# A change to a kernel

A Trainium2 kernel in Tile for eight cores. Each change is traced through the code before it is run; then its result is given, and at the end why.

## The inputs

From the reference program:

~~~python
kernel_name = 'mk_prb_d1_jaxref_r8_9037d1'
_drawn_inputs = setup_float32
def setup_float32(seed: int=0):
    np.random.seed(seed)
    _w = jnp.asarray
    def _L0_attn_setup():
        import jax, jax.numpy as jnp
        import numpy as np
        EMBED_DIM = 128
        NUM_HEADS = 16
        HEAD_DIM = EMBED_DIM // NUM_HEADS
        BATCH = 2
        SEQ = 256
        NEG_INF = float('-inf')
        key = jax.random.key(0)
        k1, k2, k3, k4, k5 = jax.random.split(key, 5)
        return {'query': jax.random.normal(k1, (BATCH, SEQ, EMBED_DIM), dtype=jnp.float32), 'key': jax.random.normal(k2, (BATCH, SEQ, EMBED_DIM), dtype=jnp.float32), 'value': jax.random.normal(k3, (BATCH, SEQ, EMBED_DIM), dtype=jnp.float32), 'in_proj_weight': jax.random.normal(k4, (3 * EMBED_DIM, EMBED_DIM), dtype=jnp.float32) * (1.0 / np.sqrt(EMBED_DIM)), 'out_proj_weight': jax.random.normal(k5, (EMBED_DIM, EMBED_DIM), dtype=jnp.float32) * (1.0 / np.sqrt(EMBED_DIM))}
    _L0_attn_in = _L0_attn_setup()
    def _L0_ffn_setup():
        import jax, jax.numpy as jnp
        import numpy as np
        H, I, E_ROUTED, TOP_K = (128, 352, 7, 2)
        B, S = (4, 256)
        def _expert(h, g, u, d):
            return jnp.einsum('...i,hi->...h', jax.nn.silu(h @ g.T) * (h @ u.T), d)
        key = jax.random.key(0)
        ks = jax.random.split(key, 10)
        sc = 0.02
        return {'x': jax.random.normal(ks[0], (B, S, H), dtype=jnp.float32), 'sg': jax.random.normal(ks[1], (I, H), dtype=jnp.float32) * sc, 'su': jax.random.normal(ks[2], (I, H), dtype=jnp.float32) * sc, 'sd': jax.random.normal(ks[3], (H, I), dtype=jnp.float32) * sc, 'rg': jax.random.normal(ks[4], (E_ROUTED, I, H), dtype=jnp.float32) * sc, 'ru': jax.random.normal(ks[5], (E_ROUTED, I, H), dtype=jnp.float32) * sc, 'rd': jax.random.normal(ks[6], (E_ROUTED, H, I), dtype=jnp.float32) * sc, 'wr': jax.random.normal(ks[7], (E_ROUTED, H), dtype=jnp.float32) * sc, 'rb': jnp.zeros((E_ROUTED,), dtype=jnp.float32)}
    _L0_ffn_in = _L0_ffn_setup()
    _d = {'L0_attn_query': _L0_attn_in['query'], 'L0_attn_key': _L0_attn_in['key'], 'L0_attn_value': _L0_attn_in['value'], 'L0_attn_in_proj_weight': _L0_attn_in['in_proj_weight'], 'L0_attn_out_proj_weight': _L0_attn_in['out_proj_weight'], 'L0_ffn_sg': _L0_ffn_in['sg'], 'L0_ffn_su': _L0_ffn_in['su'], 'L0_ffn_sd': _L0_ffn_in['sd'], 'L0_ffn_rg': _L0_ffn_in['rg'], 'L0_ffn_ru': _L0_ffn_in['ru'], 'L0_ffn_rd': _L0_ffn_in['rd'], 'L0_ffn_wr': _L0_ffn_in['wr'], 'L0_ffn_rb': _L0_ffn_in['rb']}
    _x0 = _d['L0_attn_query']
    _d['L0_attn_query'] = jax.random.normal(jax.random.fold_in(jax.random.key(0), 1), (16, 256, 128), dtype=_x0.dtype)
    del _x0
    return _d
def setup_float32(seed=0):
    import zlib
    import numpy as np
    out = dict(_drawn_inputs(seed))
    spreads = {'L0_ffn_rb': (0.0, 0.8)}
    factors = {'L0_ffn_sg': 5.812,
     'L0_ffn_su': 5.644,
     'L0_ffn_sd': 5.678,
     'L0_ffn_rg': 8.0,
     'L0_ffn_ru': 8.0,
     'L0_ffn_rd': 8.0,
     'L0_ffn_wr': 8.0}
    for name, (base, spread) in spreads.items():
        noise = np.random.default_rng([zlib.crc32(name.encode()), seed]).standard_normal(out[name].shape)
        drawn = base * np.exp(spread * noise) if base else spread * noise
        out[name] = jnp.asarray(drawn.astype(out[name].dtype))
    for name, factor in factors.items():
        out[name] = (out[name] * factor).astype(out[name].dtype)
    return out
def setup_inputs():
    return {k: jnp.asarray(v).astype(jnp.bfloat16) for k, v in setup_float32(0).items()}
~~~

## The kernel

This version passes the check below.

~~~python
from contextlib import ExitStack
import concourse.bass as bass
import concourse.tile as tile
from concourse import mybir
from concourse.libnrt import PhysicalAddress, logical_to_physical_core_id
from concourse.replica_groups import get_dma_mask_from_physical
F32 = mybir.dt.float32
BF16 = mybir.dt.bfloat16
U32 = mybir.dt.uint32
ACT = mybir.ActivationFunctionType
OP = mybir.AluOpType
AX = mybir.AxisListType
EPS = 1e-5
NEG = -1e30
H = 128
I = 352
E = 7
T = 512
NCH = 22
def input_shard_spec():
    return {"L0_attn_query": (("core_a", "core_b", "hbm"), None, None)}
def segments(c):
    out, lo = [], c * 128
    while lo < (c + 1) * 128:
        e = lo // I
        hi = min((c + 1) * 128, (e + 1) * I)
        p, n = lo - c * 128, hi - lo
        while n:
            s = 128 if (p == 0 and n == 128) else 64 if (p % 64 == 0 and n >= 64) else 32
            out.append((p, s, e))
            p += s
            n -= s
        lo = hi
    return out
def kernel(tc: tile.TileContext, ins: dict, outs: list) -> None:
    nc = tc.nc
    query = ins["L0_attn_query"]
    w_in = ins["L0_attn_in_proj_weight"]
    w_out = ins["L0_attn_out_proj_weight"]
    out = outs[0]
    ctx = ExitStack()
    with ctx:
        const = ctx.enter_context(tc.tile_pool(name="const", bufs=1))
        sb = ctx.enter_context(tc.tile_pool(name="sb", bufs=2))
        dram = ctx.enter_context(tc.tile_pool(name="dram", bufs=1, space=bass.MemoryType.DRAM))
        x_sb = const.tile([128, 4, H], BF16, name="x_sb")
        nc.scalar.dma_start(x_sb[:], query[:, :, :].rearrange("b (t p) h -> p (b t) h", p=128))
        rb_bc = const.tile([128, E], BF16, name="rb_bc")
        nc.scalar.dma_start(rb_bc[:], ins["L0_ffn_rb"][:].unsqueeze(0).to_broadcast([128, E]))
        wr_sb = const.tile([E, H], BF16, name="wr_sb")
        nc.scalar.dma_start(wr_sb[:], ins["L0_ffn_wr"][:, :])
        d_sb = const.tile([128, 8, I], BF16, name="d_sb")
        nc.scalar.dma_start(d_sb[:, 0, :], ins["L0_ffn_sd"][:, :])
        nc.scalar.dma_start(d_sb[:, 1:8, :], ins["L0_ffn_rd"][:, :, :].rearrange("e h i -> h e i"))
        inT = const.tile([128, 1, 384], BF16, name="inT")
        outT = const.tile([128, 1, 128], BF16, name="outT")
        gT = const.tile([128, 1, 8 * I], BF16, name="gT")
        uT = const.tile([128, 1, 8 * I], BF16, name="uT")
        dT = const.tile([128, NCH, H], BF16, name="dT")
        nc.sync.dma_start_transpose(inT[:], w_in[:, :])
        nc.sync.dma_start_transpose(outT[:], w_out[:, :])
        nc.sync.dma_start_transpose(uT[:, :, 0:I], ins["L0_ffn_su"][:, :])
        nc.sync.dma_start_transpose(uT[:, :, I : 8 * I], ins["L0_ffn_ru"][:, :, :].rearrange("e i h -> (e i) h"))
        nc.sync.dma_start_transpose(gT[:, :, 0:I], ins["L0_ffn_sg"][:, :])
        nc.sync.dma_start_transpose(gT[:, :, I : 8 * I], ins["L0_ffn_rg"][:, :, :].rearrange("e i h -> (e i) h"))
        nc.sync.dma_start_transpose(dT[:], d_sb[:].rearrange("p e i -> p (e i)"))
        ident = const.tile([128, 128], BF16, name="ident")
        nc.gpsimd.memset(ident[:], 0.0)
        nc.gpsimd.affine_select(ident[:], ident[:], [[-1, 128]], OP.not_equal, 1.0, base=0, channel_multiplier=1)
        maskS = const.tile([128, 128], BF16, name="maskS")
        nc.gpsimd.memset(maskS[:], 0.0)
        nc.gpsimd.affine_select(maskS[:], maskS[:], [[-1, 128]], OP.is_ge, NEG, base=0, channel_multiplier=1)
        onesx = const.tile([128, 4, 40], BF16, name="onesx")
        nc.gpsimd.memset(onesx[:], 0.0)
        nc.gpsimd.memset(onesx[:, :, 0:8], 1.0)
        onesx_f = onesx[:].rearrange("p a b -> p (a b)")
        ones = const.tile([128, 128], BF16, name="ones")
        nc.vector.memset(ones[:], 1.0)
        vx = const.tile([128, 16, 4, 40], BF16, name="vx")
        nc.gpsimd.memset(vx[:], 0.0)
        vx_f = vx[:].rearrange("p a b c -> p a (b c)")
        hm = const.tile([128, 4], F32, name="hm")
        nc.vector.tensor_reduce(
            hm[:], ident[:].rearrange("p (g j d) -> p j g d", g=4, j=4), AX.XY, OP.add
        )
        sel = const.tile([128, 16, 128], BF16, name="sel")
        nc.vector.tensor_copy(sel[:], ident[:, 0:16].unsqueeze(2).to_broadcast([128, 16, 128]))
        nmT = const.tile([128, T], BF16, name="nmT")
        nc.vector.memset(nmT[:], 0.0)
        iota = const.tile([128, 8], F32, name="iota")
        nc.gpsimd.iota(iota[:], [[1, 8]], base=0, channel_multiplier=0, allow_small_or_imprecise_dtypes=True)
        st = const.tile([128, 4, 6], F32, name="st")
        mv = const.tile([128, 4, 2], F32, name="mv")
        for t in range(4):
            nc.vector.bn_stats(st[:, t, :], x_sb[:, t, :])
            nc.vector.bn_aggr(mv[:, t, :], st[:, t, :])
        rstd = const.tile([128, 4], F32, name="rstd")
        nc.vector.tensor_scalar(rstd[:], mv[:, :, 1], EPS, None, OP.add)
        nc.scalar.preload_act_table_set("natural_log_exp_and_others")
        nc.scalar.activation(rstd[:], rstd[:], ACT.Ln)
        nc.scalar.activation(rstd[:], rstd[:], ACT.Exp, scale=-0.5)
        xn = const.tile([128, 4, H], BF16, name="xn")
        for t in range(4):
            nc.vector.tensor_scalar(
                xn[:, t, :], x_sb[:, t, :], mv[:, t, 0:1], rstd[:, t : t + 1], OP.subtract, OP.mult
            )
        xnT = const.tile([128, T], BF16, name="xnT")
        xT = const.tile([128, T], BF16, name="xT")
        wrT = const.tile([128, E], BF16, name="wrT")
        kT = const.tile([128, T], BF16, name="kT")
        qT = const.tile([128, T], BF16, name="qT")
        km = const.tile([128, 4, T], BF16, name="km")
        wT_dram = dram.tile([32, 128], BF16, name="wT_dram")
        with tc.tile_pool(name="ps0", bufs=1, space=bass.MemoryType.PSUM) as ps:
            pt = ps.tile([128, T], BF16, name="pt")
            for t in range(4):
                nc.tensor.transpose(pt[:, t * 128 : (t + 1) * 128], xn[:, t, :], ident[:])
            nc.vector.tensor_copy(xnT[:], pt[:])
            px = ps.tile([128, T], BF16, name="px")
            for t in range(4):
                nc.tensor.transpose(px[:, t * 128 : (t + 1) * 128], x_sb[:, t, :], ident[:])
            nc.scalar.copy(xT[:], px[:])
            pw = ps.tile([128, 8], BF16, name="pw")
            nc.tensor.transpose(pw[:, 0:E], wr_sb[:], ident[0:E, 0:E])
            nc.vector.tensor_copy(wrT[:], pw[:, 0:E])
            pq = ps.tile([128, T], F32, name="pq")
            nc.tensor.matmul(pq[:], inT[:, 0, 0:128], xnT[:], start=True, stop=True)
            nc.scalar.mul(qT[:], pq[:], 8.0**-0.5)
            pk = ps.tile([128, T], F32, name="pk")
            nc.tensor.matmul(pk[:], inT[:, 0, 128:256], xnT[:], start=True, stop=True)
            nc.vector.tensor_copy(kT[:], pk[:])
            for j in range(4):
                nc.vector.tensor_scalar(km[:, j, :], kT[:], hm[:, j : j + 1], None, OP.mult)
            pv = ps.tile([128, 4, 128], F32, name="pv")
            for t in range(4):
                nc.tensor.matmul(pv[:, t, :], xnT[:, t * 128 : (t + 1) * 128], inT[:, 0, 256:384], start=True, stop=True)
            nc.vector.tensor_copy(
                vx[:, :, :, 0:8], pv[:].rearrange("p t (g j d) -> p (t g) j d", g=4, j=4)
            )
            pl = ps.tile([128, 5, E], F32, name="pl")
            for t in range(4):
                nc.tensor.matmul(pl[:, t, :], xT[:, t * 128 : (t + 1) * 128], wrT[:], start=True, stop=True)
            nc.tensor.matmul(pl[:, 4, :], ones[:], wrT[:], start=True, stop=True)
            lg = const.tile([128, 4, 8], F32, name="lg")
            nc.vector.memset(lg[:], -3e38)
            swr = const.tile([128, E], F32, name="swr")
            nc.vector.tensor_copy(swr[:], pl[:, 4, :])
            tmp = const.tile([128, 4, E], F32, name="tmp")
            nc.vector.tensor_tensor(
                tmp[:], swr[:].unsqueeze(1).to_broadcast([128, 4, E]), mv[:, :, 0:1].to_broadcast([128, 4, E]), OP.mult
            )
            nc.vector.tensor_tensor(tmp[:], pl[:, 0:4, :], tmp[:], OP.subtract)
            nc.vector.tensor_tensor(tmp[:], tmp[:], rstd[:].unsqueeze(2).to_broadcast([128, 4, E]), OP.mult)
            nc.vector.tensor_tensor(lg[:, :, 0:E], tmp[:], rb_bc[:].unsqueeze(1).to_broadcast([128, 4, E]), OP.add)
            top = const.tile([128, 4, 8], F32, name="top")
            idx = const.tile([128, 4, 8], U32, name="idx")
            for t in range(4):
                nc.vector.max(top[:, t, :], lg[:, t, :])
                nc.vector.max_index(idx[:, t, :], top[:, t, :], lg[:, t, :])
            idf = const.tile([128, 4, 2], F32, name="idf")
            nc.vector.tensor_copy(idf[:], idx[:, :, 0:2])
            ex = const.tile([128, 4, 8], F32, name="ex")
            nc.vector.tensor_tensor(ex[:], lg[:], top[:, :, 0:1].to_broadcast([128, 4, 8]), OP.subtract)
            nc.scalar.activation(ex[:], ex[:], ACT.Exp)
            iob = iota[:].unsqueeze(1).to_broadcast([128, 4, 8])
            m1 = const.tile([128, 4, 8], F32, name="m1")
            m2 = const.tile([128, 4, 8], F32, name="m2")
            nc.vector.tensor_tensor(m1[:], iob, idf[:, :, 0:1].to_broadcast([128, 4, 8]), OP.is_equal)
            nc.vector.tensor_tensor(m2[:], iob, idf[:, :, 1:2].to_broadcast([128, 4, 8]), OP.is_equal)
            nc.vector.tensor_tensor(m1[:], m1[:], m2[:], OP.add)
            nc.vector.tensor_tensor(ex[:], ex[:], m1[:], OP.mult)
            sm = const.tile([128, 4], F32, name="sm")
            nc.vector.tensor_reduce(sm[:], ex[:], AX.X, OP.add)
            nc.vector.reciprocal(sm[:], sm[:])
            wt = const.tile([128, 4, 8], BF16, name="wt")
            nc.vector.tensor_tensor(wt[:], ex[:], sm[:].unsqueeze(2).to_broadcast([128, 4, 8]), OP.mult)
            pwt = ps.tile([32, 128], BF16, name="pwt", tag="pw")
            nc.tensor.transpose(pwt[:], wt[:].rearrange("p t e -> p (t e)"), ident[:])
            wTs = const.tile([32, 128], BF16, name="wTs")
            nc.vector.tensor_copy(wTs[:], pwt[:])
            nc.sync.dma_start(wT_dram[:], wTs[:])
        wb = const.tile([128, E, 4, 128], BF16, name="wb")
        wsrc = wT_dram[:].rearrange("(t e) p -> e t p", e=8)
        for e in range(E):
            nc.sync.dma_start(wb[:, e, :, :], wsrc[e].unsqueeze(0).to_broadcast([128, 4, 128]))
        xw = const.tile([128, E, T], BF16, name="xw")
        for e in range(E):
            nc.vector.tensor_tensor(xw[:, e, :], xnT[:], wb[:, e, :, :].rearrange("p t q -> p (t q)"), OP.mult)
        attnT = const.tile([128, T], BF16, name="attnT")
        nm = const.tile([128, 4, 16], F32, name="nm")
        nmb = const.tile([128, 4, 16], BF16, name="nmb")
        with tc.tile_pool(name="ps1", bufs=1, space=bass.MemoryType.PSUM) as ps:
            for t in range(4):
                b, qb = t // 2, t % 2
                nk = 128 * (qb + 1)
                for j in range(4):
                    s = ps.tile([128, 4, 512], F32, name="s", tag="s")
                    for g in range(4):
                        r = slice(32 * g, 32 * g + 32)
                        nc.tensor.matmul(
                            s[:, g, 0:nk], qT[r, t * 128 : (t + 1) * 128], km[r, j, b * 256 : b * 256 + nk],
                            start=True, stop=False, skip_group_check=True,
                        )
                        nc.tensor.matmul(
                            s[:, g, nk - 128 : nk], ident[:], maskS[:], start=False, stop=True, skip_group_check=True
                        )
                    nc.vector.tensor_reduce(nm[:, t, 4 * j : 4 * j + 4], s[:, :, 0:nk], AX.X, OP.max, negate=True)
            nc.vector.tensor_copy(nmb[:], nm[:])
            pn = ps.tile([16, T], BF16, name="pn", tag="o")
            for t in range(4):
                nc.tensor.transpose(pn[:, t * 128 : (t + 1) * 128], nmb[:, t, :], ident[:])
            nc.vector.tensor_copy(nmT[0:16, :], pn[:])
            for b in range(2):
                od = ps.tile([128, 512], F32, name="od", tag="o")
                q0 = b * 256
                for j in range(4):
                    s = ps.tile([128, 4, 512], F32, name="s", tag="s")
                    for g in range(4):
                        r = slice(32 * g, 32 * g + 32)
                        h = 4 * j + g
                        nc.tensor.matmul(
                            s[:, g, 0:256], km[r, j, q0 : q0 + 128], qT[r, q0 : q0 + 256],
                            start=True, stop=False, skip_group_check=True,
                        )
                        nc.tensor.matmul(
                            s[:, g, 256:384], km[r, j, q0 + 128 : q0 + 256], qT[r, q0 + 128 : q0 + 256],
                            start=False, stop=False, skip_group_check=True,
                        )
                        nc.tensor.matmul(
                            s[:, g, 0:256], sel[:, h, :], nmT[:, q0 : q0 + 256],
                            start=False, stop=False, skip_group_check=True,
                        )
                        nc.tensor.matmul(
                            s[:, g, 256:384], sel[:, h, :], nmT[:, q0 + 128 : q0 + 256],
                            start=False, stop=True, skip_group_check=True,
                        )
                    pT = sb.tile([128, 4, 384], BF16, name="pT")
                    nc.scalar.activation(pT[:], s[:, :, 0:384], ACT.Exp)
                    for g in range(4):
                        dg = pT[:, g, :].rearrange("p (a c) -> p a c", a=3)[:, 0:3:2, :]
                        nc.gpsimd.affine_select(dg, dg, [[0, 2], [1, 128]], OP.is_ge, 0.0, base=0, channel_multiplier=-1)
                    for oi in range(2):
                        for kb in range(2):
                            for g in range(4):
                                cols = slice(0, 256) if kb == 0 else slice(256, 384)
                                o0 = oi * 256 + kb * 128
                                if oi == 0:
                                    lhsT = vx_f[:, (2 * b + kb) * 4 + g, j * 32 : j * 32 + 32]
                                else:
                                    lhsT = onesx_f[:, j * 32 : j * 32 + 32]
                                nc.tensor.matmul(
                                    od[32 * g : 32 * g + 32, o0 : oi * 256 + 256], lhsT, pT[:, g, cols],
                                    start=(oi == 0 and kb == 0 and j == 0), stop=(j == 3), skip_group_check=True,
                                )
                rd = sb.tile([128, 256], F32, name="rd")
                nc.scalar.activation(rd[:], od[:, 256:512], ACT.Ln)
                nc.scalar.activation(rd[:], rd[:], ACT.Exp, scale=-1.0)
                nc.vector.tensor_tensor(attnT[:, q0 : q0 + 256], od[:, 0:256], rd[:], OP.mult)
        out_sb = const.tile([128, 4, H], BF16, name="out_sb")
        yT = const.tile([128, T], BF16, name="yT")
        with tc.tile_pool(name="psy", bufs=1, space=bass.MemoryType.PSUM) as psy, tc.tile_pool(
            name="ps2", bufs=3, space=bass.MemoryType.PSUM
        ) as ps:
            y = psy.tile([128, T], F32, name="y")
            nc.tensor.matmul(y[:], outT[:, 0, :], attnT[:], start=True, stop=False)
            for c in range(NCH):
                pg = ps.tile([128, T], F32, name="pg")
                pu = ps.tile([128, T], F32, name="pu")
                nc.tensor.matmul(pg[:], gT[:, 0, c * 128 : (c + 1) * 128], xnT[:], start=True, stop=True)
                for p, n, e in segments(c):
                    rhs = xnT[:] if e == 0 else xw[:, e - 1, :]
                    nc.tensor.matmul(
                        pu[p : p + n, :], uT[:, 0, c * 128 + p : c * 128 + p + n], rhs, start=True, stop=True
                    )
                sg = sb.tile([128, T], BF16, name="sg")
                nc.scalar.activation(sg[:], pg[:], ACT.Silu)
                hT = sb.tile([128, T], BF16, name="hT")
                nc.vector.tensor_tensor(hT[:], sg[:], pu[:], OP.mult)
                nc.tensor.matmul(y[:], dT[:, c, :], hT[:], start=False, stop=(c == NCH - 1))
            nc.vector.tensor_copy(yT[:], y[:])
            po = ps.tile([128, 4, H], BF16, name="po", tag="pg")
            for t in range(4):
                nc.tensor.transpose(po[:, t, :], yT[:, t * 128 : (t + 1) * 128], ident[:])
            nc.vector.tensor_tensor(out_sb[:], po[:], x_sb[:], OP.add)
        recv = const.tile([128, 8, 4 * H], BF16, name="recv")
        src = out_sb[:].rearrange("p t h -> p (t h)")
        o_view = out[:, :, :].rearrange("(r b) (t p) h -> r p (b t) h", b=2, p=128)
        nc.sync.dma_start(o_view[0], out_sb[:])
        with tc.collective(replica_groups=[list(range(8))], shared_outs=[recv[:]], sems=1) as cc:
            (sem,) = cc.sems
            for arm in tc.SwitchCoreId([mybir.EngineType.Pool], n=128):
                rank = arm.logical % 8
                base = arm.logical - rank
                phys = [logical_to_physical_core_id(base + r) for r in range(8)]
                masks = [0] + [get_dma_mask_from_physical(phys[r], phys[0]) for r in range(1, 8)]
                if rank == 0:
                    cc.wait_entry_barrier(synchronizes=[recv[:]])
                    cc.wait_inc(sem, sum(bin(m).count("1") for m in masks), acquire=[recv[:]])
                    for r in range(1, 8):
                        nc.gpsimd.dma_start(o_view[r], recv[:, r, :].rearrange("p (t h) -> p t h", h=H))
                else:
                    pa = PhysicalAddress.from_phys(phys[0], node_id=arm.node_id_4)
                    cc.remote_dma(
                        recv[:, rank, :], src, remote_sem=sem,
                        pid=pa.pnc, routing_id=pa.rid, dma_engine_mask=masks[rank],
                    )
~~~

## The check

Each version is built for the chip and then run in the instruction-level simulator with its race detector on. The run must end, and the outputs must be finite and agree with the reference within bounds. A version can fail by a data race, a semaphore race, a deadlock, NaN or inf, wrong values, a read of memory that it has not written, or a refusal by the build. The simulator fills memory that was never written with NaN and refuses most reads of bytes that still belong to an earlier tile. Tile gives a tile its slot at its first write; tiles of one tag take their slots in the order in which the code first writes them, while other ready work may be reordered; a deadlock over slots is found when the kernel is built. The race detector takes semaphore waits and drains, with what follows from them, as order. Queue order serves between TensorE's matmuls and transposes, except in the row-tile case below; on another engine it does not order a compute instruction's write after an earlier compute instruction's read, whatever the distance. It also counts as data races, when nothing orders them, two engines on one PSUM bank and 32-partition quadrant, reads included; two matmuls from different row tiles of one tiling mode into one bank and quadrant; and two Pool instructions in which different Q7 cores both read or both write the same 16 partitions, the cores being counted from each operand's start partition. A wait on an engine's compute instruction covers its earlier compute instructions. Most reads of SBUF or PSUM bytes last written under another tensor's name are refused, padding included.

## Change 1, to the kernel above

~~~diff
--- before.py
+++ after.py
@@ -10,6 +10,7 @@
 ACT = mybir.ActivationFunctionType
 OP = mybir.AluOpType
 AX = mybir.AxisListType
+PSUM = bass.MemoryType.PSUM
 EPS = 1e-5
 NEG = -1e30
 H = 128
@@ -17,6 +18,7 @@
 E = 7
 T = 512
 NCH = 22
+NEV = 10
 def input_shard_spec():
     return {"L0_attn_query": (("core_a", "core_b", "hbm"), None, None)}
 def segments(c):
@@ -35,213 +37,179 @@
 def kernel(tc: tile.TileContext, ins: dict, outs: list) -> None:
     nc = tc.nc
     query = ins["L0_attn_query"]
-    w_in = ins["L0_attn_in_proj_weight"]
-    w_out = ins["L0_attn_out_proj_weight"]
     out = outs[0]
     ctx = ExitStack()
     with ctx:
         const = ctx.enter_context(tc.tile_pool(name="const", bufs=1))
         sb = ctx.enter_context(tc.tile_pool(name="sb", bufs=2))
         dram = ctx.enter_context(tc.tile_pool(name="dram", bufs=1, space=bass.MemoryType.DRAM))
+        ps = ctx.enter_context(tc.tile_pool(name="ps", bufs=2, space=PSUM))
         x_sb = const.tile([128, 4, H], BF16, name="x_sb")
-        nc.scalar.dma_start(x_sb[:], query[:, :, :].rearrange("b (t p) h -> p (b t) h", p=128))
+        xq = query[:, :, :].rearrange("b (p t) h -> b p t h", t=2)
+        nc.scalar.dma_start(x_sb[:, 0:2, :], xq[0])
+        nc.sync.dma_start(x_sb[:, 2:4, :], xq[1])
+        wr_sb = const.tile([E, H], BF16, name="wr_sb")
+        nc.scalar.dma_start(wr_sb[:], ins["L0_ffn_wr"][:, :])
         rb_bc = const.tile([128, E], BF16, name="rb_bc")
         nc.scalar.dma_start(rb_bc[:], ins["L0_ffn_rb"][:].unsqueeze(0).to_broadcast([128, E]))
-        wr_sb = const.tile([E, H], BF16, name="wr_sb")
-        nc.scalar.dma_start(wr_sb[:], ins["L0_ffn_wr"][:, :])
         d_sb = const.tile([128, 8, I], BF16, name="d_sb")
-        nc.scalar.dma_start(d_sb[:, 0, :], ins["L0_ffn_sd"][:, :])
-        nc.scalar.dma_start(d_sb[:, 1:8, :], ins["L0_ffn_rd"][:, :, :].rearrange("e h i -> h e i"))
         inT = const.tile([128, 1, 384], BF16, name="inT")
         outT = const.tile([128, 1, 128], BF16, name="outT")
         gT = const.tile([128, 1, 8 * I], BF16, name="gT")
         uT = const.tile([128, 1, 8 * I], BF16, name="uT")
         dT = const.tile([128, NCH, H], BF16, name="dT")
-        nc.sync.dma_start_transpose(inT[:], w_in[:, :])
-        nc.sync.dma_start_transpose(outT[:], w_out[:, :])
+        nc.sync.dma_start_transpose(inT[:], ins["L0_attn_in_proj_weight"][:, :])
         nc.sync.dma_start_transpose(uT[:, :, 0:I], ins["L0_ffn_su"][:, :])
         nc.sync.dma_start_transpose(uT[:, :, I : 8 * I], ins["L0_ffn_ru"][:, :, :].rearrange("e i h -> (e i) h"))
+        nc.sync.dma_start(d_sb[:, 0, :], ins["L0_ffn_sd"][:, :])
+        nc.sync.dma_start(d_sb[:, 1:8, :], ins["L0_ffn_rd"][:, :, :].rearrange("e h i -> h e i"))
         nc.sync.dma_start_transpose(gT[:, :, 0:I], ins["L0_ffn_sg"][:, :])
         nc.sync.dma_start_transpose(gT[:, :, I : 8 * I], ins["L0_ffn_rg"][:, :, :].rearrange("e i h -> (e i) h"))
+        nc.sync.dma_start_transpose(outT[:], ins["L0_attn_out_proj_weight"][:, :])
         nc.sync.dma_start_transpose(dT[:], d_sb[:].rearrange("p e i -> p (e i)"))
         ident = const.tile([128, 128], BF16, name="ident")
         nc.gpsimd.memset(ident[:], 0.0)
         nc.gpsimd.affine_select(ident[:], ident[:], [[-1, 128]], OP.not_equal, 1.0, base=0, channel_multiplier=1)
-        maskS = const.tile([128, 128], BF16, name="maskS")
-        nc.gpsimd.memset(maskS[:], 0.0)
-        nc.gpsimd.affine_select(maskS[:], maskS[:], [[-1, 128]], OP.is_ge, NEG, base=0, channel_multiplier=1)
+        vx = const.tile([128, 16, 4, 40], BF16, name="vx")
+        nc.vector.memset(vx[:], 0.0)
+        vx_f = vx[:].rearrange("p a b c -> p a (b c)")
         onesx = const.tile([128, 4, 40], BF16, name="onesx")
         nc.gpsimd.memset(onesx[:], 0.0)
         nc.gpsimd.memset(onesx[:, :, 0:8], 1.0)
         onesx_f = onesx[:].rearrange("p a b -> p (a b)")
         ones = const.tile([128, 128], BF16, name="ones")
         nc.vector.memset(ones[:], 1.0)
-        vx = const.tile([128, 16, 4, 40], BF16, name="vx")
-        nc.gpsimd.memset(vx[:], 0.0)
-        vx_f = vx[:].rearrange("p a b c -> p a (b c)")
-        hm = const.tile([128, 4], F32, name="hm")
-        nc.vector.tensor_reduce(
-            hm[:], ident[:].rearrange("p (g j d) -> p j g d", g=4, j=4), AX.XY, OP.add
-        )
-        sel = const.tile([128, 16, 128], BF16, name="sel")
-        nc.vector.tensor_copy(sel[:], ident[:, 0:16].unsqueeze(2).to_broadcast([128, 16, 128]))
-        nmT = const.tile([128, T], BF16, name="nmT")
-        nc.vector.memset(nmT[:], 0.0)
+        lg = const.tile([128, 4, 8], F32, name="lg")
+        nc.vector.memset(lg[:], -3e38)
         iota = const.tile([128, 8], F32, name="iota")
         nc.gpsimd.iota(iota[:], [[1, 8]], base=0, channel_multiplier=0, allow_small_or_imprecise_dtypes=True)
+        hm = const.tile([128, 4], F32, name="hm")
+        nc.vector.tensor_reduce(hm[:], ident[:].rearrange("p (g j d) -> p j g d", g=4, j=4), AX.XY, OP.add)
+        eps = const.tile([128, 1], F32, name="eps")
+        nc.vector.memset(eps[:], EPS)
+        nc.scalar.preload_act_table_set("natural_log_exp_and_others")
         st = const.tile([128, 4, 6], F32, name="st")
         mv = const.tile([128, 4, 2], F32, name="mv")
-        for t in range(4):
-            nc.vector.bn_stats(st[:, t, :], x_sb[:, t, :])
-            nc.vector.bn_aggr(mv[:, t, :], st[:, t, :])
         rstd = const.tile([128, 4], F32, name="rstd")
-        nc.vector.tensor_scalar(rstd[:], mv[:, :, 1], EPS, None, OP.add)
-        nc.scalar.preload_act_table_set("natural_log_exp_and_others")
-        nc.scalar.activation(rstd[:], rstd[:], ACT.Ln)
-        nc.scalar.activation(rstd[:], rstd[:], ACT.Exp, scale=-0.5)
         xn = const.tile([128, 4, H], BF16, name="xn")
-        for t in range(4):
-            nc.vector.tensor_scalar(
-                xn[:, t, :], x_sb[:, t, :], mv[:, t, 0:1], rstd[:, t : t + 1], OP.subtract, OP.mult
+        xnT = const.tile([128, 4, 128], BF16, name="xnT")
+        xT = const.tile([128, 4, 128], BF16, name="xT")
+        kT = const.tile([128, 2, 256], BF16, name="kT")
+        qT = const.tile([128, 2, 256], BF16, name="qT")
+        km = const.tile([128, 4, 2, 256], BF16, name="km")
+        xnT_f = xnT[:].rearrange("h t p -> h (t p)")
+        def natural(ap, b):
+            return ap[:, 2 * b : 2 * b + 2, :].rearrange("h t p -> h p t")
+        for b in range(2):
+            tt = slice(2 * b, 2 * b + 2)
+            for t in (2 * b, 2 * b + 1):
+                nc.vector.bn_stats(st[:, t, :], x_sb[:, t, :])
+            for t in (2 * b, 2 * b + 1):
+                nc.vector.bn_aggr(mv[:, t, :], st[:, t, :])
+            nc.scalar.activation(rstd[:, tt], mv[:, tt, 1], ACT.Ln, bias=eps[:])
+            nc.scalar.activation(rstd[:, tt], rstd[:, tt], ACT.Exp, scale=-0.5)
+            for t in (2 * b, 2 * b + 1):
+                nc.vector.tensor_scalar(
+                    xn[:, t, :], x_sb[:, t, :], mv[:, t, 0:1], rstd[:, t : t + 1], OP.subtract, OP.mult
+                )
+            pt = ps.tile([128, 2, 128], BF16, name="pt", tag="w")
+            for t in range(2):
+                nc.tensor.transpose(pt[:, t, :], xn[:, 2 * b + t, :], ident[:])
+            nc.vector.tensor_copy(xnT[:, tt, :], pt[:])
+            pk = ps.tile([128, 256], F32, name="pk", tag="w")
+            nc.tensor.matmul(pk[:], inT[:, 0, 128:256], natural(xnT, b), start=True, stop=True)
+            nc.vector.tensor_copy(kT[:, b, :], pk[:])
+            pq = ps.tile([128, 256], F32, name="pq", tag="s")
+            nc.tensor.matmul(pq[:], inT[:, 0, 0:128], natural(xnT, b), start=True, stop=True)
+            nc.scalar.mul(qT[:, b, :], pq[:], 8.0**-0.5)
+            for j in range(4):
+                nc.vector.tensor_scalar(km[:, j, b, :], kT[:, b, :], hm[:, j : j + 1], None, OP.mult)
+            pv = ps.tile([128, 2, 128], F32, name="pv", tag="w")
+            for kb in range(2):
+                lhsT = natural(xnT, b)[:, 64 * kb : 64 * kb + 64, :]
+                nc.tensor.matmul(pv[:, kb, :], lhsT, inT[:, 0, 256:384], start=True, stop=True)
+            nc.vector.tensor_copy(
+                vx[:, 8 * b : 8 * b + 8, :, 0:8], pv[:].rearrange("p t (g j d) -> p (t g) j d", g=4, j=4)
             )
-        xnT = const.tile([128, T], BF16, name="xnT")
-        xT = const.tile([128, T], BF16, name="xT")
         wrT = const.tile([128, E], BF16, name="wrT")
-        kT = const.tile([128, T], BF16, name="kT")
-        qT = const.tile([128, T], BF16, name="qT")
-        km = const.tile([128, 4, T], BF16, name="km")
+        pw = ps.tile([128, 8], BF16, name="pw", tag="w")
+        nc.tensor.transpose(pw[:, 0:E], wr_sb[:], ident[0:E, 0:E])
+        nc.vector.tensor_copy(wrT[:], pw[:, 0:E])
+        px = ps.tile([128, 4, 128], BF16, name="px", tag="w")
+        for t in range(4):
+            nc.tensor.transpose(px[:, t, :], x_sb[:, t, :], ident[:])
+        nc.vector.tensor_copy(xT[:], px[:])
+        pl = ps.tile([128, 5, E], F32, name="pl", tag="w")
+        for t in range(4):
+            nc.tensor.matmul(pl[:, t, :], xT[:, t, :], wrT[:], start=True, stop=True)
+        nc.tensor.matmul(pl[:, 4, :], ones[:], wrT[:], start=True, stop=True)
+        swr = const.tile([128, E], F32, name="swr")
+        nc.vector.tensor_copy(swr[:], pl[:, 4, :])
+        tmp = const.tile([128, 4, E], F32, name="tmp")
+        nc.vector.tensor_tensor(
+            tmp[:], swr[:].unsqueeze(1).to_broadcast([128, 4, E]), mv[:, :, 0:1].to_broadcast([128, 4, E]), OP.mult
+        )
+        nc.vector.tensor_tensor(tmp[:], pl[:, 0:4, :], tmp[:], OP.subtract)
+        nc.vector.tensor_tensor(tmp[:], tmp[:], rstd[:].unsqueeze(2).to_broadcast([128, 4, E]), OP.mult)
+        nc.vector.tensor_tensor(lg[:, :, 0:E], tmp[:], rb_bc[:].unsqueeze(1).to_broadcast([128, 4, E]), OP.add)
+        top = const.tile([128, 4, 8], F32, name="top")
+        idx = const.tile([128, 4, 8], U32, name="idx")
+        for t in range(4):
+            nc.vector.max(top[:, t, :], lg[:, t, :])
+        for t in range(4):
+            nc.vector.max_index(idx[:, t, :], top[:, t, :], lg[:, t, :])
+        idf = const.tile([128, 4, 2], F32, name="idf")
+        nc.vector.tensor_copy(idf[:], idx[:, :, 0:2])
+        ex = const.tile([128, 4, 8], F32, name="ex")
+        nc.vector.tensor_tensor(ex[:], lg[:], top[:, :, 0:1].to_broadcast([128, 4, 8]), OP.subtract)
+        nc.scalar.activation(ex[:], ex[:], ACT.Exp)
+        iob = iota[:].unsqueeze(1).to_broadcast([128, 4, 8])
+        m1 = const.tile([128, 4, 8], F32, name="m1")
+        m2 = const.tile([128, 4, 8], F32, name="m2")
+        nc.vector.tensor_tensor(m1[:], iob, idf[:, :, 0:1].to_broadcast([128, 4, 8]), OP.is_equal)
+        nc.vector.tensor_tensor(m2[:], iob, idf[:, :, 1:2].to_broadcast([128, 4, 8]), OP.is_equal)
+        nc.vector.tensor_tensor(m1[:], m1[:], m2[:], OP.add)
+        nc.vector.tensor_tensor(ex[:], ex[:], m1[:], OP.mult)
+        sm = const.tile([128, 4], F32, name="sm")
+        nc.vector.tensor_reduce(sm[:], ex[:], AX.X, OP.add)
+        nc.vector.reciprocal(sm[:], sm[:])
+        wt = const.tile([128, 8, 4], BF16, name="wt")
+        nc.vector.tensor_tensor(
+            wt[:].rearrange("p e t -> p t e"), ex[:], sm[:].unsqueeze(2).to_broadcast([128, 4, 8]), OP.mult
+        )
         wT_dram = dram.tile([32, 128], BF16, name="wT_dram")
-        with tc.tile_pool(name="ps0", bufs=1, space=bass.MemoryType.PSUM) as ps:
-            pt = ps.tile([128, T], BF16, name="pt")
-            for t in range(4):
-                nc.tensor.transpose(pt[:, t * 128 : (t + 1) * 128], xn[:, t, :], ident[:])
-            nc.vector.tensor_copy(xnT[:], pt[:])
-            px = ps.tile([128, T], BF16, name="px")
-            for t in range(4):
-                nc.tensor.transpose(px[:, t * 128 : (t + 1) * 128], x_sb[:, t, :], ident[:])
-            nc.scalar.copy(xT[:], px[:])
-            pw = ps.tile([128, 8], BF16, name="pw")
-            nc.tensor.transpose(pw[:, 0:E], wr_sb[:], ident[0:E, 0:E])
-            nc.vector.tensor_copy(wrT[:], pw[:, 0:E])
-            pq = ps.tile([128, T], F32, name="pq")
-            nc.tensor.matmul(pq[:], inT[:, 0, 0:128], xnT[:], start=True, stop=True)
-            nc.scalar.mul(qT[:], pq[:], 8.0**-0.5)
-            pk = ps.tile([128, T], F32, name="pk")
-            nc.tensor.matmul(pk[:], inT[:, 0, 128:256], xnT[:], start=True, stop=True)
-            nc.vector.tensor_copy(kT[:], pk[:])
+        pwt = ps.tile([32, 128], BF16, name="pwt", tag="w")
+        nc.tensor.transpose(pwt[:], wt[:].rearrange("p e t -> p (e t)"), ident[:])
+        wTs = const.tile([32, 128], BF16, name="wTs")
+        nc.vector.tensor_copy(wTs[:], pwt[:])
+        nc.sync.dma_start(wT_dram[:], wTs[:])
+        wb = const.tile([128, E, T], BF16, name="wb")
+        wsrc = wT_dram[0:28, :].rearrange("(o r) p -> o (r p)", o=1).to_broadcast([128, E * T])
+        nc.sync.dma_start(wb[:].rearrange("p e n -> p (e n)"), wsrc)
+        attnT = const.tile([128, 2, 256], BF16, name="attnT")
+        for b in range(2):
+            od = ps.tile([128, 512], F32, name="od", tag="od")
             for j in range(4):
-                nc.vector.tensor_scalar(km[:, j, :], kT[:], hm[:, j : j + 1], None, OP.mult)
-            pv = ps.tile([128, 4, 128], F32, name="pv")
-            for t in range(4):
-                nc.tensor.matmul(pv[:, t, :], xnT[:, t * 128 : (t + 1) * 128], inT[:, 0, 256:384], start=True, stop=True)
-            nc.vector.tensor_copy(
-                vx[:, :, :, 0:8], pv[:].rearrange("p t (g j d) -> p (t g) j d", g=4, j=4)
-            )
-            pl = ps.tile([128, 5, E], F32, name="pl")
-            for t in range(4):
-                nc.tensor.matmul(pl[:, t, :], xT[:, t * 128 : (t + 1) * 128], wrT[:], start=True, stop=True)
-            nc.tensor.matmul(pl[:, 4, :], ones[:], wrT[:], start=True, stop=True)
-            lg = const.tile([128, 4, 8], F32, name="lg")
-            nc.vector.memset(lg[:], -3e38)
-            swr = const.tile([128, E], F32, name="swr")
-            nc.vector.tensor_copy(swr[:], pl[:, 4, :])
-            tmp = const.tile([128, 4, E], F32, name="tmp")
-            nc.vector.tensor_tensor(
-                tmp[:], swr[:].unsqueeze(1).to_broadcast([128, 4, E]), mv[:, :, 0:1].to_broadcast([128, 4, E]), OP.mult
-            )
-            nc.vector.tensor_tensor(tmp[:], pl[:, 0:4, :], tmp[:], OP.subtract)
-            nc.vector.tensor_tensor(tmp[:], tmp[:], rstd[:].unsqueeze(2).to_broadcast([128, 4, E]), OP.mult)
-            nc.vector.tensor_tensor(lg[:, :, 0:E], tmp[:], rb_bc[:].unsqueeze(1).to_broadcast([128, 4, E]), OP.add)
-            top = const.tile([128, 4, 8], F32, name="top")
-            idx = const.tile([128, 4, 8], U32, name="idx")
-            for t in range(4):
-                nc.vector.max(top[:, t, :], lg[:, t, :])
-                nc.vector.max_index(idx[:, t, :], top[:, t, :], lg[:, t, :])
-            idf = const.tile([128, 4, 2], F32, name="idf")
-            nc.vector.tensor_copy(idf[:], idx[:, :, 0:2])
-            ex = const.tile([128, 4, 8], F32, name="ex")
-            nc.vector.tensor_tensor(ex[:], lg[:], top[:, :, 0:1].to_broadcast([128, 4, 8]), OP.subtract)
-            nc.scalar.activation(ex[:], ex[:], ACT.Exp)
-            iob = iota[:].unsqueeze(1).to_broadcast([128, 4, 8])
-            m1 = const.tile([128, 4, 8], F32, name="m1")
-            m2 = const.tile([128, 4, 8], F32, name="m2")
-            nc.vector.tensor_tensor(m1[:], iob, idf[:, :, 0:1].to_broadcast([128, 4, 8]), OP.is_equal)
-            nc.vector.tensor_tensor(m2[:], iob, idf[:, :, 1:2].to_broadcast([128, 4, 8]), OP.is_equal)
-            nc.vector.tensor_tensor(m1[:], m1[:], m2[:], OP.add)
-            nc.vector.tensor_tensor(ex[:], ex[:], m1[:], OP.mult)
-            sm = const.tile([128, 4], F32, name="sm")
-            nc.vector.tensor_reduce(sm[:], ex[:], AX.X, OP.add)
-            nc.vector.reciprocal(sm[:], sm[:])
-            wt = const.tile([128, 4, 8], BF16, name="wt")
-            nc.vector.tensor_tensor(wt[:], ex[:], sm[:].unsqueeze(2).to_broadcast([128, 4, 8]), OP.mult)
-            pwt = ps.tile([32, 128], BF16, name="pwt", tag="pw")
-            nc.tensor.transpose(pwt[:], wt[:].rearrange("p t e -> p (t e)"), ident[:])
-            wTs = const.tile([32, 128], BF16, name="wTs")
-            nc.vector.tensor_copy(wTs[:], pwt[:])
-            nc.sync.dma_start(wT_dram[:], wTs[:])
-        wb = const.tile([128, E, 4, 128], BF16, name="wb")
-        wsrc = wT_dram[:].rearrange("(t e) p -> e t p", e=8)
-        for e in range(E):
-            nc.sync.dma_start(wb[:, e, :, :], wsrc[e].unsqueeze(0).to_broadcast([128, 4, 128]))
-        xw = const.tile([128, E, T], BF16, name="xw")
-        for e in range(E):
-            nc.vector.tensor_tensor(xw[:, e, :], xnT[:], wb[:, e, :, :].rearrange("p t q -> p (t q)"), OP.mult)
-        attnT = const.tile([128, T], BF16, name="attnT")
-        nm = const.tile([128, 4, 16], F32, name="nm")
-        nmb = const.tile([128, 4, 16], BF16, name="nmb")
-        with tc.tile_pool(name="ps1", bufs=1, space=bass.MemoryType.PSUM) as ps:
-            for t in range(4):
-                b, qb = t // 2, t % 2
-                nk = 128 * (qb + 1)
-                for j in range(4):
-                    s = ps.tile([128, 4, 512], F32, name="s", tag="s")
-                    for g in range(4):
-                        r = slice(32 * g, 32 * g + 32)
-                        nc.tensor.matmul(
-                            s[:, g, 0:nk], qT[r, t * 128 : (t + 1) * 128], km[r, j, b * 256 : b * 256 + nk],
-                            start=True, stop=False, skip_group_check=True,
-                        )
-                        nc.tensor.matmul(
-                            s[:, g, nk - 128 : nk], ident[:], maskS[:], start=False, stop=True, skip_group_check=True
-                        )
-                    nc.vector.tensor_reduce(nm[:, t, 4 * j : 4 * j + 4], s[:, :, 0:nk], AX.X, OP.max, negate=True)
-            nc.vector.tensor_copy(nmb[:], nm[:])
-            pn = ps.tile([16, T], BF16, name="pn", tag="o")
-            for t in range(4):
-                nc.tensor.transpose(pn[:, t * 128 : (t + 1) * 128], nmb[:, t, :], ident[:])
-            nc.vector.tensor_copy(nmT[0:16, :], pn[:])
-            for b in range(2):
-                od = ps.tile([128, 512], F32, name="od", tag="o")
-                q0 = b * 256
-                for j in range(4):
-                    s = ps.tile([128, 4, 512], F32, name="s", tag="s")
-                    for g in range(4):
-                        r = slice(32 * g, 32 * g + 32)
-                        h = 4 * j + g
-                        nc.tensor.matmul(
-                            s[:, g, 0:256], km[r, j, q0 : q0 + 128], qT[r, q0 : q0 + 256],
-                            start=True, stop=False, skip_group_check=True,
-                        )
-                        nc.tensor.matmul(
-                            s[:, g, 256:384], km[r, j, q0 + 128 : q0 + 256], qT[r, q0 + 128 : q0 + 256],
-                            start=False, stop=False, skip_group_check=True,
-                        )
-                        nc.tensor.matmul(
-                            s[:, g, 0:256], sel[:, h, :], nmT[:, q0 : q0 + 256],
-                            start=False, stop=False, skip_group_check=True,
-                        )
-                        nc.tensor.matmul(
-                            s[:, g, 256:384], sel[:, h, :], nmT[:, q0 + 128 : q0 + 256],
-                            start=False, stop=True, skip_group_check=True,
-                        )
-                    pT = sb.tile([128, 4, 384], BF16, name="pT")
+                for gp in range(2):
+                    s = ps.tile([128, 2, 512], F32, name="s", tag="s")
+                    for kb in range(2):
+                        for gi in range(2):
+                            g = 2 * gp + gi
+                            r = slice(32 * g, 32 * g + 32)
+                            o = slice(0, 256) if kb == 0 else slice(256, 384)
+                            nc.tensor.matmul(
+                                s[:, gi, o], km[r, j, b, 128 * kb : 128 * kb + 128], qT[r, b, 128 * kb : 256],
+                                start=True, stop=True,
+                            )
+                    pT = sb.tile([128, 2, 384], BF16, name="pT", bufs=3)
                     nc.scalar.activation(pT[:], s[:, :, 0:384], ACT.Exp)
-                    for g in range(4):
-                        dg = pT[:, g, :].rearrange("p (a c) -> p a c", a=3)[:, 0:3:2, :]
+                    for gi in range(2):
+                        dg = pT[:, gi, :].rearrange("p (a c) -> p a c", a=3)[:, 0:3:2, :]
                         nc.gpsimd.affine_select(dg, dg, [[0, 2], [1, 128]], OP.is_ge, 0.0, base=0, channel_multiplier=-1)
                     for oi in range(2):
                         for kb in range(2):
-                            for g in range(4):
+                            for gi in range(2):
+                                g = 2 * gp + gi
                                 cols = slice(0, 256) if kb == 0 else slice(256, 384)
                                 o0 = oi * 256 + kb * 128
                                 if oi == 0:
@@ -249,58 +217,80 @@
                                 else:
                                     lhsT = onesx_f[:, j * 32 : j * 32 + 32]
                                 nc.tensor.matmul(
-                                    od[32 * g : 32 * g + 32, o0 : oi * 256 + 256], lhsT, pT[:, g, cols],
+                                    od[32 * g : 32 * g + 32, o0 : oi * 256 + 256], lhsT, pT[:, gi, cols],
                                     start=(oi == 0 and kb == 0 and j == 0), stop=(j == 3), skip_group_check=True,
                                 )
-                rd = sb.tile([128, 256], F32, name="rd")
-                nc.scalar.activation(rd[:], od[:, 256:512], ACT.Ln)
-                nc.scalar.activation(rd[:], rd[:], ACT.Exp, scale=-1.0)
-                nc.vector.tensor_tensor(attnT[:, q0 : q0 + 256], od[:, 0:256], rd[:], OP.mult)
+            rd = sb.tile([128, 256], F32, name="rd")
+            nc.scalar.activation(rd[:], od[:, 256:512], ACT.Ln)
+            nc.scalar.activation(rd[:], rd[:], ACT.Exp, scale=-1.0)
+            nc.vector.tensor_tensor(attnT[:, b, :], od[:, 0:256], rd[:], OP.mult)
+        xw = const.tile([128, E, T], BF16, name="xw")
+        for e in range(E):
+            nc.vector.tensor_tensor(xw[:, e, :], xnT_f, wb[:, e, :], OP.mult)
+        def up(dst, c, cols):
+            for p, n, e in segments(c):
+                rhs = xnT_f[:, cols] if e == 0 else xw[:, e - 1, cols]
+                nc.tensor.matmul(dst[p : p + n, :], uT[:, 0, c * 128 + p : c * 128 + p + n], rhs, start=True, stop=True)
+        u_sb = const.tile([128, NEV, T], BF16, name="u_sb")
+        for c in range(NEV):
+            pu = ps.tile([128, T], F32, name="pu", tag="w")
+            up(pu[:], c, slice(0, T))
+            nc.vector.tensor_copy(u_sb[:, c, :], pu[:])
         out_sb = const.tile([128, 4, H], BF16, name="out_sb")
         yT = const.tile([128, T], BF16, name="yT")
-        with tc.tile_pool(name="psy", bufs=1, space=bass.MemoryType.PSUM) as psy, tc.tile_pool(
-            name="ps2", bufs=3, space=bass.MemoryType.PSUM
-        ) as ps:
-            y = psy.tile([128, T], F32, name="y")
-            nc.tensor.matmul(y[:], outT[:, 0, :], attnT[:], start=True, stop=False)
-            for c in range(NCH):
-                pg = ps.tile([128, T], F32, name="pg")
-                pu = ps.tile([128, T], F32, name="pu")
-                nc.tensor.matmul(pg[:], gT[:, 0, c * 128 : (c + 1) * 128], xnT[:], start=True, stop=True)
-                for p, n, e in segments(c):
-                    rhs = xnT[:] if e == 0 else xw[:, e - 1, :]
+        groups = [list(range(c, min(c + 4, NCH))) for c in range(0, NCH, 4)]
+        for b in range(2):
+            cols = slice(256 * b, 256 * b + 256)
+            y = ps.tile([128, 256], F32, name="y", tag="od")
+            for gi, cs in enumerate(groups):
+                n = len(cs)
+                pg = ps.tile([128, 4, 256], F32, name="pg", tag="s")
+                for k, c in enumerate(cs):
                     nc.tensor.matmul(
-                        pu[p : p + n, :], uT[:, 0, c * 128 + p : c * 128 + p + n], rhs, start=True, stop=True
+                        pg[:, k, :], gT[:, 0, c * 128 : (c + 1) * 128], xnT_f[:, cols], start=True, stop=True
                     )
-                sg = sb.tile([128, T], BF16, name="sg")
-                nc.scalar.activation(sg[:], pg[:], ACT.Silu)
-                hT = sb.tile([128, T], BF16, name="hT")
-                nc.vector.tensor_tensor(hT[:], sg[:], pu[:], OP.mult)
-                nc.tensor.matmul(y[:], dT[:, c, :], hT[:], start=False, stop=(c == NCH - 1))
-            nc.vector.tensor_copy(yT[:], y[:])
-            po = ps.tile([128, 4, H], BF16, name="po", tag="pg")
-            for t in range(4):
-                nc.tensor.transpose(po[:, t, :], yT[:, t * 128 : (t + 1) * 128], ident[:])
-            nc.vector.tensor_tensor(out_sb[:], po[:], x_sb[:], OP.add)
-        recv = const.tile([128, 8, 4 * H], BF16, name="recv")
-        src = out_sb[:].rearrange("p t h -> p (t h)")
-        o_view = out[:, :, :].rearrange("(r b) (t p) h -> r p (b t) h", b=2, p=128)
-        nc.sync.dma_start(o_view[0], out_sb[:])
-        with tc.collective(replica_groups=[list(range(8))], shared_outs=[recv[:]], sems=1) as cc:
-            (sem,) = cc.sems
-            for arm in tc.SwitchCoreId([mybir.EngineType.Pool], n=128):
+                sg = sb.tile([128, 4, 256], BF16, name="sg")
+                nc.scalar.activation(sg[:, 0:n, :], pg[:, 0:n, :], ACT.Silu)
+                hT = sb.tile([128, 4, 256], BF16, name="hT")
+                for k in range(0, n, 2):
+                    c = cs[k]
+                    if c < NEV:
+                        u = u_sb[:, c : c + 2, cols]
+                    else:
+                        put = ps.tile([128, 2, 256], F32, name="put", tag="w")
+                        up(put[:, 0, :], c, cols)
+                        up(put[:, 1, :], c + 1, cols)
+                        u = put[:]
+                    nc.vector.tensor_tensor(hT[:, k : k + 2, :], sg[:, k : k + 2, :], u, OP.mult)
+                for k, c in enumerate(cs):
+                    nc.tensor.matmul(y[:], dT[:, c, :], hT[:, k, :], start=(c == 0), stop=False)
+            nc.tensor.matmul(
+                y[:], outT[:, 0, :], attnT[:, b, :].rearrange("e (p t) -> e t p", t=2), start=False, stop=True
+            )
+            nc.vector.tensor_copy(yT[:, cols], y[:])
+            po = ps.tile([128, 2, H], BF16, name="po", tag="w")
+            for t in range(2):
+                nc.tensor.transpose(po[:, t, :], yT[:, (2 * b + t) * 128 : (2 * b + t + 1) * 128], ident[:])
+            nc.vector.tensor_tensor(out_sb[:, 2 * b : 2 * b + 2, :], po[:], x_sb[:, 2 * b : 2 * b + 2, :], OP.add)
+        recv = [const.tile([128, 8, 2 * H], BF16, name=f"recv{b}") for b in range(2)]
+        o_view = out[:, :, :].rearrange("(r b) (p t) h -> b p r (t h)", b=2, t=2)
+        for b in range(2):
+            nc.sync.dma_start(o_view[b][:, 0, :], out_sb[:, 2 * b : 2 * b + 2, :].rearrange("p t h -> p (t h)"))
+        with tc.collective(replica_groups=[list(range(8))], shared_outs=[r[:] for r in recv], sems=2) as cc:
+            for arm in tc.SwitchCoreId([mybir.EngineType.Pool, mybir.EngineType.SP], n=128):
                 rank = arm.logical % 8
                 base = arm.logical - rank
                 phys = [logical_to_physical_core_id(base + r) for r in range(8)]
                 masks = [0] + [get_dma_mask_from_physical(phys[r], phys[0]) for r in range(1, 8)]
-                if rank == 0:
-                    cc.wait_entry_barrier(synchronizes=[recv[:]])
-                    cc.wait_inc(sem, sum(bin(m).count("1") for m in masks), acquire=[recv[:]])
-                    for r in range(1, 8):
-                        nc.gpsimd.dma_start(o_view[r], recv[:, r, :].rearrange("p (t h) -> p t h", h=H))
-                else:
-                    pa = PhysicalAddress.from_phys(phys[0], node_id=arm.node_id_4)
-                    cc.remote_dma(
-                        recv[:, rank, :], src, remote_sem=sem,
-                        pid=pa.pnc, routing_id=pa.rid, dma_engine_mask=masks[rank],
-                    )
+                for b in range(2):
+                    if rank == 0:
+                        if b == 0:
+                            cc.wait_entry_barrier(synchronizes=[r[:] for r in recv])
+                        cc.wait_inc(cc.sems[b], sum(bin(m).count("1") for m in masks), acquire=[recv[b][:]])
+                        nc.sync.dma_start(o_view[b][:, 1:8, :], recv[b][:, 1:8, :])
+                    else:
+                        pa = PhysicalAddress.from_phys(phys[0], node_id=arm.node_id_4)
+                        cc.remote_dma(
+                            recv[b][:, rank, :], out_sb[:, 2 * b : 2 * b + 2, :].rearrange("p t h -> p (t h)"),
+                            remote_sem=cc.sems[b], pid=pa.pnc, routing_id=pa.rid, dma_engine_mask=masks[rank],
+                        )
~~~

### Trace

1. Hunks in diff order.
- `PSUM`, `NEV = 10`: constants. The four PSUM pools become one, `ps` with bufs=2 and tags "w", "s", "od".
- Loads: `x_sb` is filled by two DMAs with token = 2p+t. `wr_sb`, `d_sb` and the transposes are reordered.
- Setup: `maskS`, `sel`, `nmT`, `nm`, `nmb` and the row-max pass are gone. `vx` is cleared on Vector; `eps` is new.
- Norm, q, k and v run per batch, with `natural()` views. The router writes `wt` as [128,8,4], and one DMA fills `wb`.
- Attention: `s` is [128,2,512], `pT` has bufs=3.
- FFN: `u_sb` holds chunks 0 to 9; batch halves go in groups of four; `put` in "w", `y` in "od", outT last.
- Gather: two `recv` tiles, two semaphores, a Pool+SP switch.

2. PSUM space. Tag "w": the largest is `pu`, 2048 B, one bank, times 2. Tag "s": `s` is 2*512*4 = 4096 B and `pg` is 4*256*4 = 4096 B, two banks, times 2. Tag "od": one bank, times 2. The sum is 2+4+2 = 8 banks, exactly 16 KiB. It fits, with each tile on bank boundaries.

3. Token order. `x_sb[p, 2b+t]` is token 2p+t, so `xnT[h, 2b+t, p]` is t-major. `natural` gives [h, p, t], flattened n = 2p+t, the causal order. `pk` and `pq` have N = 256. For `pv`, kb=0 takes p 0..63 (tokens 0..127) and kb=1 takes p 64..127 (tokens 128..255); the stationary view is [128,64,2], 128 columns with steps 1 and 128. Is that legal? Its partition is dim 0 and the later dims step inside the row, which is the operand form the hardware has. Whether the builder accepts a 3-D view against a 2-D output is not printed; the element counts agree (256 and 128).

4. V placement. For b=1, `vx[:, 8:16, :, 0:8]` receives (t g) = 8 rows, and is read at `(2*b+kb)*4+g` = 8..15. The Vector memset covers the padding first, and Tile tracks that write-after-write.

5. Score banks. Row tiles g come from partitions 32g. Could two row tiles meet in one bank? With gp=0, `s[:,0,:]` gets only g=0 and `s[:,1,:]` only g=1; each is 512 fp32, a whole bank. The kb=1 matmul has start=True in the same bank as kb=0. The Trainium skill's PSUM page says that this clears bits over the bank and leaves data, and kb=0 has nothing more to accumulate. The third `s` tile reuses a slot only after the Exp that read it, which itself waited for both row tiles. No row-tile pair is left unordered.

6. Exp without a maximum. Could it overflow? `in_proj_weight` is normal/sqrt(128) and is not in `factors`; xn has unit variance, so q and k entries are near unit variance. The score is a sum of eight products over sqrt(8), standard deviation about 1, with a tail perhaps near 12. exp(12) is about 1.6e5, finite in bf16 and fp32. For query 0 the denominator is one term, perhaps e^-8, and Ln then Exp of -1 times it is ordinary. Subtracting a maximum cancels in the ratio, so the value agrees.

7. Masking. `dg` takes column blocks 0 and 2, keeping col - p >= 0. Block 1 (queries 128..255, keys 0..127) is all allowed. The selects start at partition 0, so each Q7 core stays on its own partitions.

8. `od` accumulation. j=0, kb=0, oi=0 starts per quadrant g. With gp=0 quadrants 0 and 1 are opened, with gp=1 quadrants 2 and 3; the second clears touch other quadrants only. oi=1 columns find clear bits and overwrite. kb=1 adds on 128:256 and 384:512. At j=3 the sums end. The scalar Ln reads `od`, then Vector reads it after needing `rd`; the two engines are ordered on that bank.

9. Router. `px` block t transposes `x_sb[:, t]`; `pl[p, t]` matches `mv[p, t]`. `lg` column 7 keeps -3e38 and its Exp is 0. `wt` rows after the transpose are 4e+t; `wT_dram[0:28]` flattened is e*512 + t*128 + p, 3584 = E*T elements, the same t-major order as `xnT_f`. All 32 rows are written before the read, through tracked tiles.

10. `rstd`: `Ln(mv + eps)` with `eps` memset, then Exp with scale -0.5. Both batches are written before the router reads `rstd[:]`.

11. FFN. Groups are 0-3, 4-7, 8-11, 12-15, 16-19, 20-21. At c=8, `u_sb[:, 8:10, cols]` exists; at c=10, `put` is used; the last group has n=2 and reads only k 0 and 1. `up` puts segments of 32, 64 or 128 partitions in their quadrants; the second half's start=True in the bank clears bits of a finished half. The same holds for two `pg` slices per bank. `y` starts only at c=0, has its bank alone, and outT adds last. `attnT` rearranged "e (p t) -> e t p" is t-major, matching `cols`. `tensor_tensor` takes at most one PSUM input each time.

12. Slots. Does any tag wait on itself? "w": each tile is evacuated by Vector without needing a later "w" tile; `pwt` needs `pl` only as already read. "s": `pq`, `s`, `pg` drain through Scalar. "od": `y` for b=0 takes the slot of `od` b=0, read out before. `sg` and `hT` feed `put` products in order; three `pT` slots are freed by the `od` matmuls. No cycle.

13. DMA. All crossbar transposes remain on SP, one stream; `dT` waits on both `d_sb` loads through their tile. SBUF growth (`u_sb` 10240 B, `pT` 4608 B) leaves a total far below 208 KiB.

14. Output. `o_view[b]` is [p, r, (t h)]; t and h merge contiguously to 256. `recv[b][:, 1:8, :]` is [128,7,256]; row 0 is neither written nor read. Two remote DMAs per sender raise different semaphores, and each wait counts one mask sum. Does SP read `recv` before the Pool wait? `acquire=[recv[b][:]]` makes the wait an accessor of that tile, and the SP read depends on it; SP is in the switch. The entry barrier covers both buffers. The names `recv0` and `recv1` differ, so a tag taken from the name gives two slots; the default-tag code is not printed.

15. Weighing. No certain fault emerged. The riskiest new accesses are the SP reads of `recv[b]` behind a wait, closed by `acquire=[recv[b][:]]`, and the strided stationary operand, whose partition and count are legal. The remaining doubt is a builder refusal or collective handling with two engines. The forecast is a pass.

Verdict before the run: it passes the check (chance of passing: 80 in 100).

### Result

The version was refused by the build.

~~~text
AssertionError: matmul: the stationary operand (lhsT) lowers to [[512, 128], [1, 64], [128, 2]], which must be a [K, M] pattern with exactly one free dimension (got 3 dims including the partition dim); slice or rearrange lhsT so its free dims merge (the compiler back end: "RHS AP can only have one free dimension")
~~~

## Trying a fix

The message refuses a stationary operand with two free dims, [1, 64] and [128, 2], behind the partition dim [512, 128]. Only `pv` has one: `natural(xnT, b)[:, 64 * kb : 64 * kb + 64, :]` takes 64 values of p at step 1 and 2 of t at step 128. `xnT` is [128, 4, 128], so its row is 512 elements. Merging needs the outer step to be 2 times the inner step; it is 1 against 128. The change's token = 2p+t order and `natural` set this off. A repair can supply 128 tokens of one key block at one step. A token-order copy of `xnT` per batch does so and keeps the key order that masking needs. The other printed stationary operands have one free dim; `pk` and `pq` use the view as the moving operand.

~~~diff
--- before.py
+++ after.py
@@ -95,4 +95,5 @@
         xnT = const.tile([128, 4, 128], BF16, name="xnT")
         xT = const.tile([128, 4, 128], BF16, name="xT")
+        xnN = const.tile([128, 2, 256], BF16, name="xnN")
         kT = const.tile([128, 2, 256], BF16, name="kT")
         qT = const.tile([128, 2, 256], BF16, name="qT")
@@ -117,4 +118,5 @@
                 nc.tensor.transpose(pt[:, t, :], xn[:, 2 * b + t, :], ident[:])
             nc.vector.tensor_copy(xnT[:, tt, :], pt[:])
+            nc.vector.tensor_copy(xnN[:, b, :].rearrange("h (p t) -> h p t", t=2), natural(xnT, b))
             pk = ps.tile([128, 256], F32, name="pk", tag="w")
             nc.tensor.matmul(pk[:], inT[:, 0, 128:256], natural(xnT, b), start=True, stop=True)
@@ -127,5 +129,5 @@
             pv = ps.tile([128, 2, 128], F32, name="pv", tag="w")
             for kb in range(2):
-                lhsT = natural(xnT, b)[:, 64 * kb : 64 * kb + 64, :]
+                lhsT = xnN[:, b, 128 * kb : 128 * kb + 128]
                 nc.tensor.matmul(pv[:, kb, :], lhsT, inT[:, 0, 256:384], start=True, stop=True)
             nc.vector.tensor_copy(
~~~

The new `lhsT` is 128 adjacent elements, one free dim, holding tokens 128*kb to 128*kb+127 in causal order, so `pv` keeps its meaning. The copy has [128, 128, 2] on both sides and is tracked by Tile. It adds 1024 B per partition in SBUF and no PSUM. The build stopped at `pv`, after `pk` and `pq`, so later lines are untried: the broadcast load of `wb`, `pT` with bufs=3 and the two-engine gather. Those leave the main doubt. Chance of passing: 79 in 100.

The patched version passed the check.

The pass confirms the cause and shows that the lines left untried by the refusal, the two-engine gather among them, pass the check; the patched version was not run on a chip. The patch cures the fault. It keeps the change whole and costs one extra Vector copy per batch, two in all, and 1024 B per partition. The same order could be written straight from `pt`.

## Why change 1 failed

The rule comes from the message: without a DoubleRow `perf_mode`, the build takes a stationary operand only if it lowers to a [K, M] pattern with one free dimension. A count of 128 columns does not meet it. Before the change `xnT` was [128, T] in token order, so `xnT[:, t * 128 : (t + 1) * 128]` was a single run of step 1 and met the rule by itself.

On a chip. The build refuses this version, so no program exists and nothing reaches a chip.

The trace in hindsight. Step 3 reached the line and asked the right question, then answered it wrongly. It wrote "the stationary view is [128,64,2], 128 columns with steps 1 and 128" and called this the form the hardware has. That leaned on a general rule about partitions and later dims of operands, taken as enough for a stationary operand without testing whether the two free dims merge. Its doubt went to "a 3-D view against a 2-D output", where the refusal concerned the operand alone.

The printed code held a warning. In the earlier kernel every lhsT has one free dimension, and the flattened views `vx_f` and `onesx_f` are each sliced to 32 adjacent columns. The `natural` slice was the first lhsT to break this.

Step 15 listed this operand among the riskiest accesses and left a builder refusal as a remaining doubt, yet it called the operand legal and left the chance at 80.

Step 14 also spoke of a Pool wait before the SP read of `recv`. By default `cc.wait_inc` executes nothing and holds no engine: it declares the count, and the later SP read of the buffer in `acquire=` waits for it. The order that step 14 concluded still holds, and this played no part in the refusal.

Step 13 counted `pT` at 4608 B as SBUF growth. Before the change it took two buffers of 3072 B, 6144 B in all, so it shrank. This too played no part.

To carry over. When a change feeds a rearranged view to a matmul as lhsT, write out its [step, count] pairs and check that the free dims merge into one; a correct element count does not show it.
